# First-layer ReLU merged over a pair of edge groups, with SBUF space rearranged to make room

A Trainium2 kernel in Tile, reviewed for correctness before it was run.

## The reference

~~~python
import numpy as np
import jax
import jax.numpy as jnp
def _softmax(x, axis=-1):
    return jax.nn.softmax(x, axis=axis)
def _gelu(x):
    return jax.nn.gelu(x, approximate=True)
def _silu(x):
    return jax.nn.silu(x)
def _sigmoid(x):
    return jax.nn.sigmoid(x)
def _layernorm(x, axis=-1, eps=1e-05):
    m = jnp.mean(x, axis=axis, keepdims=True)
    v = jnp.var(x, axis=axis, keepdims=True)
    return (x - m) / jnp.sqrt(v + eps)
def _scatter_add(tgt, idx, src, axis=0):
    return tgt.at[idx].add(src)
def _segment_sum(src, seg, n):
    return jax.ops.segment_sum(src, seg, n)
kernel_name = 'mk_gnn_resnorm_d1_gnn_r8_42d599'
def setup_inputs(seed: int=0):
    np.random.seed(seed)
    _w = jnp.asarray
    def _rec_inputs():
        import jax
        import jax.numpy as jnp
        _gk = jax.random.key(seed)
        x = -0.000202 + 1 * jax.random.normal(jax.random.fold_in(_gk, 1), (6250, 128), jnp.float32)
        src = jax.random.randint(jax.random.fold_in(_gk, 2), (100000,), 0, 6250, jnp.int32)
        dst = jnp.minimum((6250 * jax.random.uniform(jax.random.fold_in(_gk, 3), (100000,)) ** 2.0).astype(jnp.int32), 49999)
        _o = jnp.argsort(dst, stable=True)
        src = src[_o]
        dst = dst[_o]
        return (x, src, dst)
    x, src, dst = _rec_inputs()
    def _L0_gnn_setup():
        import jax, jax.numpy as jnp
        import numpy as np
        N_NODES = 6250
        N_EDGES = 100000
        NODE_DIM = 128
        HIDDEN = 256
        def _glorot(key, shape):
            fan_in, fan_out = (shape[0], shape[1])
            lim = np.sqrt(6.0 / (fan_in + fan_out)).astype(np.float32)
            return jax.random.uniform(key, shape, jnp.float32, -lim, lim)
        key = jax.random.key(seed)
        ks = jax.random.split(key, 12)
        node_features = jax.random.normal(ks[0], (N_NODES, NODE_DIM), jnp.float32)
        edge_index = jax.random.randint(ks[1], (2, N_EDGES), 0, N_NODES, jnp.int64)
        return {'node_features': node_features, 'edge_index': edge_index, 'Wm1': _glorot(ks[2], (2 * NODE_DIM, HIDDEN)), 'bm1': jnp.zeros((HIDDEN,), jnp.float32), 'Wm2': _glorot(ks[3], (HIDDEN, HIDDEN)), 'bm2': jnp.zeros((HIDDEN,), jnp.float32), 'Wm3': _glorot(ks[4], (HIDDEN, NODE_DIM)), 'bm3': jnp.zeros((NODE_DIM,), jnp.float32), 'Wn1': _glorot(ks[5], (2 * NODE_DIM, HIDDEN)), 'bn1': jnp.zeros((HIDDEN,), jnp.float32), 'Wn2': _glorot(ks[6], (HIDDEN, NODE_DIM)), 'bn2': jnp.zeros((NODE_DIM,), jnp.float32)}
    _L0_gnn_all = _L0_gnn_setup()
    _L0_gnn_in = {k: v for k, v in _L0_gnn_all.items() if k in ('Wm1', 'bm1', 'Wm2', 'bm2', 'Wm3', 'bm3', 'Wn1', 'bn1', 'Wn2', 'bn2')}
    del _L0_gnn_all
    return {'x': x, 'src': src, 'dst': dst, 'L0_gnn_Wm1': _L0_gnn_in['Wm1'], 'L0_gnn_bm1': _L0_gnn_in['bm1'], 'L0_gnn_Wm2': _L0_gnn_in['Wm2'], 'L0_gnn_bm2': _L0_gnn_in['bm2'], 'L0_gnn_Wm3': _L0_gnn_in['Wm3'], 'L0_gnn_bm3': _L0_gnn_in['bm3'], 'L0_gnn_Wn1': _L0_gnn_in['Wn1'], 'L0_gnn_bn1': _L0_gnn_in['bn1'], 'L0_gnn_Wn2': _L0_gnn_in['Wn2'], 'L0_gnn_bn2': _L0_gnn_in['bn2']}
def reference(x, src, dst, L0_gnn_Wm1, L0_gnn_bm1, L0_gnn_Wm2, L0_gnn_bm2, L0_gnn_Wm3, L0_gnn_bm3, L0_gnn_Wn1, L0_gnn_bn1, L0_gnn_Wn2, L0_gnn_bn2):
    import jax
    import jax.numpy as jnp
    def _L0_gnn_ref(node_features, edge_index, Wm1, bm1, Wm2, bm2, Wm3, bm3, Wn1, bn1, Wn2, bn2):
        import jax, jax.numpy as jnp
        import numpy as np
        N_NODES = 6250
        N_EDGES = 100000
        NODE_DIM = 128
        HIDDEN = 256
        def _glorot(key, shape):
            fan_in, fan_out = (shape[0], shape[1])
            lim = np.sqrt(6.0 / (fan_in + fan_out)).astype(np.float32)
            return jax.random.uniform(key, shape, jnp.float32, -lim, lim)
        num_nodes = node_features.shape[0]
        row, col = (edge_index[0], edge_index[1])
        msg_in = jnp.concatenate([node_features[row], node_features[col]], axis=-1)
        h = jax.nn.relu(msg_in @ Wm1 + bm1)
        h = jax.nn.relu(h @ Wm2 + bm2)
        messages = h @ Wm3 + bm3
        agg = jax.ops.segment_sum(messages, col, num_segments=num_nodes)
        count = jax.ops.segment_sum(jnp.ones((messages.shape[0],), messages.dtype), col, num_segments=num_nodes)
        agg = agg / jnp.clip(count, 1.0)[:, None]
        node_in = jnp.concatenate([node_features, agg], axis=-1)
        upd = jax.nn.relu(node_in @ Wn1 + bn1) @ Wn2 + bn2
        return node_features + upd
    edge_index = jnp.stack([src, dst])
    x = _layernorm(x + _L0_gnn_ref(x, edge_index, L0_gnn_Wm1, L0_gnn_bm1, L0_gnn_Wm2, L0_gnn_bm2, L0_gnn_Wm3, L0_gnn_bm3, L0_gnn_Wn1, L0_gnn_bn1, L0_gnn_Wn2, L0_gnn_bn2), axis=-1)
    return x
_drawn_inputs = setup_inputs
def setup_inputs(seed=0):
    import zlib
    import numpy as np
    out = dict(_drawn_inputs(seed))
    spreads = {'L0_gnn_bm1': (0.0, 0.79),
     'L0_gnn_bm2': (0.0, 0.382),
     'L0_gnn_bm3': (0.0, 0.382),
     'L0_gnn_bn1': (0.0, 0.1),
     'L0_gnn_bn2': (0.0, 0.1)}
    factors = {}
    for name, (base, spread) in spreads.items():
        noise = np.random.default_rng([zlib.crc32(name.encode()), seed]).standard_normal(out[name].shape)
        drawn = base * np.exp(spread * noise) if base else spread * noise
        out[name] = jnp.asarray(drawn.astype(out[name].dtype))
    for name, factor in factors.items():
        out[name] = (out[name] * factor).astype(out[name].dtype)
    return out
~~~

## The kernel before

This version passed the check below.

Parts that the change does not touch are left out, as marked.

~~~python
import math
from contextlib import ExitStack
import concourse.bass as bass
import concourse.tile as tile
from concourse import mybir
from concourse.bass import ds
from concourse.masks import make_identity
from concourse._compat import with_exitstack
F32 = mybir.dt.float32
BF16 = mybir.dt.bfloat16
I32 = mybir.dt.int32
AF = mybir.ActivationFunctionType
ALU = mybir.AluOpType
AX = mybir.AxisListType
ENG = mybir.EngineType
PSUM = bass.MemoryType.PSUM
DRAM = bass.MemoryType.DRAM
P = 128
EPS = 1e-5
NONE = 16384
WN = 32
WB = 21
LATE = 6
QUADS = 42 - LATE
HALVES = 54 - LATE
PAIRS = 80 - LATE
XS = 1
B_FIRST = 4
B_EARLY = 8
B_FROM = 10
# ... lines 31 to 48 left out
):
    nc = tc.nc
    N, D = x.shape
    E = src.shape[0]
    H = wm1.shape[1]
    HC = H // P
    GT = 4
    GE = GT * P
    HE = 2 * P
    NG = -(-E // GE)
    NGF = E // GE
    LAST = E - NGF * GE
    LT = -(-LAST // P)
    NT = -(-N // P)
    NTF = N // P
    NPAD = NT * P
    NQ = 2 * WN
    R = NG // 2
    assert D == P and HC == 2 and NG == NGF + 1 and NG == 2 * R and R <= P and NG % 4 == 0
    assert E % 16 == 0 and (N - 1) + N // 16 * WB + WB < NONE
    assert LT == 2 and N < NONE and GT * WN == P and NTF % 4 == 0 and NT == NTF + 1 and B_EARLY % 4 == 0
    assert N - 1 + WB + 1 <= NPAD and 3 * WB + 1 == NQ
    assert QUADS % 2 == 0 and LATE % 2 == 0 and QUADS < HALVES < PAIRS < R - LATE and (PAIRS - QUADS) % 2 == 0
    NACC = N + WN
    LE = LATE * 2 * GE
    GL = NG - 2 * LATE
    assert (E - LE) % 16 == 0 and GL % 4 == 0
    REGIONS = ((0, QUADS, GT), (QUADS, PAIRS, 2), (PAIRS, R - LATE, 1), (R - LATE, R - 2, GT), (R - 2, R, 2))
    wide_of = [n for r0, r1, n in REGIONS for _ in range(2 * (r1 - r0))]
    unit_at, units = [], 0
    for g in range(NG):
        unit_at.append(units)
        units += GT // wide_of[g]
    const = ctx.enter_context(tc.tile_pool(name="const", bufs=1))
    dram = ctx.enter_context(tc.tile_pool(name="dram", bufs=1, space=DRAM))
    srcT = const.tile([P, NG, GT], I32, name="srcT")
    srcX = const.tile([P, 2 * XS, GT], I32, name="srcX")
    srcP = const.tile([P, 4, GT], I32, name="srcP")
    dloc = const.tile([P, NG, GT], F32, name="dloc")
    starts_i = const.tile([WN + 1, NG * GT], I32, name="starts_i")
    tilei, uniti = starts_i[0:1], starts_i[WN:WN + 1]
    morei = const.tile([1, NG], I32, name="morei")
    again_i = const.tile([1, 1], I32, name="again_i")
    RT = 2 * GT
    least = const.tile([R, RT], F32, name="least")
    ints = const.tile([R, RT + 2], I32, name="ints")
    x_sb = const.tile([P, NT, D], F32, name="x_sb")
    xT = const.tile([P, NT * P], F32, name="xT")
    acc = const.tile([P, HC + 1, NACC], F32, name="acc")
    atab = dram.tile([NT * P, H], F32, name="atab")
    btab = dram.tile([NPAD, 3, H], BF16, name="btab")
    reltab = dram.tile([2, NG, HE], BF16, name="reltab")
    dpad = dram.tile([NG * GE], I32, name="dpad")
    basetab = dram.tile([NG * GT], F32, name="basetab")
    idle = const.tile([P, HE], BF16, name="idle")
    nc.vector.memset(idle, 0.0)
    ident = const.tile([P, P], F32, name="ident")
    make_identity(nc, ident)
    iota_n = const.tile([P, 1, WN], F32, name="iota_n")
    nc.gpsimd.iota(iota_n, pattern=[[0, 1], [1, WN]], base=0, channel_multiplier=0,
                   allow_small_or_imprecise_dtypes=True)
    iota_b = const.tile([P, 1, WN], F32, name="iota_b")
    nc.vector.tensor_copy(iota_b, iota_n)
    nc.vector.memset(iota_b[:, :, WB:], 4.0 * NONE)
    row_i = const.tile([P, 1], I32, name="row_i")
    nc.gpsimd.iota(row_i, pattern=[[0, 1]], base=0, channel_multiplier=1)
    in_pairs = const.tile([R, 1], F32, name="in_pairs")
    in_quads = const.tile([R, 1], F32, name="in_quads")
    in_halves = const.tile([R, 1], F32, name="in_halves")
    late = const.tile([R, 1], F32, name="late")
    nc.vector.tensor_scalar(late, row_i[:R], float(R - LATE), None, op0=ALU.is_ge)
# ... lines 120 to 123 left out
    NB = 2 * P
    pieces = [(max(n0, WN), min(n0 + NB, N)) for n0 in range(0, N, NB)] + [(0, WN)]
    def due_row(n1):
        u = math.sqrt(n1 / N)
        return math.ceil((u + 5.5 * math.sqrt(u * (1 - u) / E)) * E / (2 * GE))
    assert due_row(WN) > LATE
    due = [min(due_row(n1), R) - LATE for _, n1 in pieces[:-1]] + [R]
    ended = const.tile([R, 1], F32, name="ended")
    nc.vector.memset(ended, 0.0)
    made = const.tile([R, 1], F32, name="made")
    nc.vector.tensor_scalar(made, row_i[:R], float(P), float(-P - WB - 1), op0=ALU.mult, op1=ALU.add)
    nc.vector.tensor_scalar(made, made, float(B_FIRST * P - WB - 1), float(N - 1), op0=ALU.max, op1=ALU.min)
    p_i = const.tile([P, 1], I32, name="p_i")
    for h in range(2):
# ... lines 138 to 140 left out
    iota_p = const.tile([P, 1], F32, name="iota_p")
    past = const.tile([P, 1], F32, name="past")
# ... lines 143 to 145 left out
    row_of = const.tile([P, 1], F32, name="row_of")
# ... lines 147 to 152 left out
    eps = const.tile([P, 1], F32, name="eps")
    nc.vector.memset(eps, EPS)
    zero = const.tile([P, 1], F32, name="zero")
    nc.vector.memset(zero, 0.0)
    def load_rows(eng, t, edges):
        row = 2 * GE
        last = (E - LE) // row
        for r0, r1, e in ((0, last // 16 * 16, LE), (last // 16 * 16, last, LE + last // 16 * 16 * row), (R - LATE, R, 0)):
# ... lines 161 to 163 left out
    w1 = const.tile([P, 2, H], F32, name="w1")
    w2 = const.tile([P, HC, H], F32, name="w2")
    w3 = const.tile([P, HC, D], F32, name="w3")
    b1 = const.tile([P, HC], F32, name="b1")
    b2 = const.tile([P, HC], F32, name="b2")
    nb2 = const.tile([P, 1, H], F32, name="nb2")
    b3 = const.tile([P, 1], F32, name="b3")
    b23 = const.tile([P, 1], F32, name="b23")
    bu1 = const.tile([P, HC], F32, name="bu1")
    wu1 = const.tile([P, 2, H], F32, name="wu1")
    wu2 = const.tile([P, HC, D], F32, name="wu2")
    bu2 = const.tile([P, 1, D], F32, name="bu2")
    x_flat = x_sb.rearrange("p t d -> p (t d)")
    NH = GT * (H + 1)
    h2s = [x_flat[:, k * NH:(k + 1) * NH].rearrange("p (j h) -> p j h", j=GT) for k in range(4)]
    SPARE = 4 * NH
    assert SPARE + 2 * 3 * H + 2 * H <= NT * P
# ... lines 181 to 187 left out
    def scratch(at, n, p=P):
        return acc_flat[:p, at:at + n]
    x_rows = [scratch(g * GE, GE).rearrange("p (j d) -> p j d", j=GT) for g in range(2 * XS)]
    x_turned = [scratch((2 * XS + k) * GE, GE) for k in range(2)]
    assert (XS + 1) * 2 * GE <= NACC
    AT = 2 * NACC
    dst_f = scratch(AT + 5 * 2 * GE, 2 * GE, R).rearrange("r (s e) -> r s e", s=2)
    BT = 2 * GE * (XS + 1)
    b_more, b_last = (scratch(BT + k * 2 * H, 2 * H).rearrange("p (t h) -> p t h", t=2) for k in range(2))
# ... lines 197 to 199 left out
    def b_term(t0, pbt, bt, rest, last):
        m = min(2, NT - t0)
        i = t0 % 4
        terms = bt[:, i:i + m]
        if not last:
            nc.scalar.copy(terms[:, :, 0], pbt[:, :m])
            nc.vector.tensor_sub(rest[:, :m], pbt[:, :m], terms[:, :, 0])
            return
        nc.scalar.copy(terms[:, :, 1], rest[:, :m])
        nc.vector.tensor_sub(terms[:, :, 2], rest[:, :m], terms[:, :, 1])
        if i + m == 4 or t0 + m == NT:
            n0 = (t0 - i) * P
# ... lines 212 to 231 left out
    ld = edge.enter_context(tc.tile_pool(name="ld", bufs=4, side="right"))
    halves = [slice(h * NQ, (h + 1) * NQ) for h in range(2)]
    def places(q):
        rb = ld.tile([P, 4, HE], BF16, name="places", bufs=2)
        for h, half in enumerate(halves):
            rows = reltab[h, 4 * q:4 * q + 4].rearrange("(o g) e -> o g e", o=1)
            nc.sync.dma_start(rb[half], rows.to_broadcast([NQ, 4, HE]))
        return rb
    with tc.tile_pool(name="prep", bufs=1) as prep, tc.tile_pool(name="pp", bufs=3, space=PSUM) as pp, tc.tile_pool(
        name="pb", bufs=5, space=PSUM
    ) as pb:
        src_i, dst_i = (scratch(AT + k * 2 * GE, 2 * GE, R).bitcast(I32) for k in range(2))
        real, src_f, rel = (scratch(AT + k * 2 * GE, 2 * GE, R) for k in (2, 3, 4))
        assert AT + 6 * 2 * GE <= 3 * NACC
        tail = (E - LE) % (2 * GE)
        HEAD = 2 * XS * GT
        src_h = prep.tile([HEAD, P], I32, name="src_h")
        src_hf = prep.tile([HEAD, P], F32, name="src_hf")
        nc.vector.memset(src_i[64:, tail:], 0)
        nc.vector.memset(dst_i[64:, tail:], NONE)
        with tc.high_priority():
            nc.scalar.dma_start(w1, wm1.rearrange("(k p) h -> p k h", p=P))
            xb = x[:NTF * P, :].rearrange("(b p i) d -> p b i d", p=P, i=4)
            for i0 in (0, 2):
                nc.sync.dma_start(x_sb[:, i0:i0 + 2, :], xb[:, 0, i0:i0 + 2])
            nc.sync.dma_start(src_h, src[LE:LE + HEAD * P].rearrange("(c p) -> c p", p=P))
            nc.vector.tensor_copy(src_hf, src_h)
            t = 4
            for n in (4, 8, 8, 8, 8, 8):
                n = min(n, NTF - t)
                nc.sync.dma_start(x_sb[:, t:t + n, :].rearrange("p (b i) d -> p b i d", i=4),
                                  xb[:, t // 4:(t + n) // 4])
# ... lines 264 to 269 left out
            nc.sync.dma_start(x_sb[:N - NTF * P, NTF, :], x[NTF * P:, :])
        with nc.allow_non_contiguous_dma(reason="a bias, one value a partition"):
            nc.scalar.dma_start(b1, bm1.rearrange("(c p) -> p c", p=P))
        nc.sync.dma_start(nb2[:, 0, :], bm2.rearrange("(o h) -> o h", o=1).to_broadcast([P, H]))
        nc.sync.dma_start(w2, wm2.rearrange("(k p) h -> p k h", p=P))
        nc.vector.memset(xT[:, N:], 0.0)
        most = prep.tile([R, RT], F32, name="most")
        span_i = prep.tile([R, RT], I32, name="span_i")
        more = prep.tile([R, 2, RT], F32, name="more")
        offs = prep.tile([R, 2, RT], F32, name="offs")
        first_of = prep.tile([R, RT], F32, name="first_of")
        worst = prep.tile([R, 2, 2], F32, name="worst")
        def by_tile(ap):
            return ap.rearrange("r (k e) -> r k e", e=P)
        def index_work():
# ... lines 285 to 288 left out
            yield
            nc.vector.tensor_reduce(most, by_tile(real), AX.X, ALU.max)
            yield
            nc.vector.tensor_tensor(most, most, least, op=ALU.max)
            nc.vector.tensor_sub(most, most, least)
            nc.vector.tensor_scalar(span_i, most, 5.0, 0.0, op0=ALU.subtract, op1=ALU.max)
            nc.vector.tensor_scalar(span_i, span_i, 4, None, op0=ALU.logical_shift_right)
            nc.vector.tensor_copy(more[:, 0], span_i)
# ... lines 297 to 308 left out
            yield
            nc.vector.tensor_tensor(by_tile(rel.bitcast(BF16)[:, :2 * GE]), by_tile(dst_i),
                                    first_of.rearrange("r (k o) -> r k o", o=1).to_broadcast([R, RT, P]),
                                    op=ALU.subtract)
            nc.sync.dma_start(reltab.rearrange("h (r s) e -> r s h e", s=2),
                              rel.bitcast(BF16)[:, :2 * GE].rearrange("r (s h e) -> r s h e", s=2, h=2))
            yield
            for s in range(2):
                nc.vector.tensor_copy(src_f[:, s * GE:(s + 1) * GE].rearrange("r (u q e) -> r u q e", u=GT, q=GT),
                                      src_i[:, s * GE:(s + 1) * GE].rearrange("r (q u e) -> r u q e", q=GT, u=GT))
            yield
            over = more[:, 1]
            nc.vector.tensor_add(over, most, quad)
            nc.vector.tensor_add(first_of, most, pair)
            nc.vector.scalar_tensor_tensor(over, over, float(WB - WN), first_of, op0=ALU.add, op1=ALU.max)
            nc.vector.tensor_scalar(over, over, float(WB - 1), None, op0=ALU.subtract)
            nc.vector.scalar_tensor_tensor(over, quad, -1.0, over, op0=ALU.mult, op1=ALU.max)
            nc.vector.scalar_tensor_tensor(over, pair, -1.0, over, op0=ALU.mult, op1=ALU.max)
            nc.vector.tensor_scalar(first_of, least, ended, -1.0, op0=ALU.subtract, op1=ALU.mult)
            nc.vector.tensor_tensor(over, over, first_of, op=ALU.max)
            nc.vector.scalar_tensor_tensor(first_of, most, 1.0 - WN, least, op0=ALU.add, op1=ALU.add)
            nc.vector.scalar_tensor_tensor(over, first_of, late, over, op0=ALU.mult, op1=ALU.max)
            nc.vector.tensor_reduce(worst, more.rearrange("r t (s j) -> r t s j", s=2), AX.X, ALU.max)
            nc.vector.tensor_scalar(worst[:, 1], worst[:, 1], 0.0, 1.0, op0=ALU.max, op1=ALU.min)
            nc.vector.tensor_copy(ints[:, :RT], least)
            nc.vector.scalar_tensor_tensor(ints[:, RT:], worst[:, 0], 1.0, worst[:, 1], op0=ALU.add, op1=ALU.mult)
# ... lines 335 to 347 left out
        BLOCKS = -(-NT // 4)
        a_rows = [scratch(NACC + k * GT * H, GT * H).rearrange("p (i h) -> p i h", i=GT) for k in range(NACC // (GT * H))]
        def heads():
            ph = pp.tile([P, HEAD], F32, name="ph", tag="pp")
# ... lines 352 to 358 left out
        def products(t0, m, k):
            pbt = pb.tile([P, 2, H], F32, name="pbt")
# ... lines 361 to 370 left out
        def turn(t0):
            m = min(4, NT - t0)
            pt = pp.tile([P, 4, P], F32, name="pt", tag="pp")
# ... lines 374 to 381 left out
        def source_columns(s):
            ps = pp.tile([P, GT, R], F32, name="ps", tag="pp")
            for j in range(GT):
                nc.tensor.transpose(ps[:, j, :], src_f[:, s * GE + j * P:s * GE + (j + 1) * P], ident[:R, :R])
            nc.vector.tensor_copy(srcT.rearrange("p (r s) j -> p s j r", s=2)[:, s], ps)
        def x_turn(g):
            px, xt = pp.tile([P, GT * P], F32, name="px", tag="pp"), x_turned[g % 2]
# ... lines 389 to 392 left out
        busy = pp.tile([P, 2, HE], F32, name="busy", tag="pp")
        for k in range(14):
            nc.tensor.matmul(busy[:, k % 2], idle[:, :P], idle, start=True, stop=True)
        turn(0)
        heads()
        for k in range(4):
            nc.tensor.matmul(busy[:, k % 2], idle[:, :P], idle, start=True, stop=True)
        work = index_work()
        early = []
        for i in range(BLOCKS):
            tiles = range(4 * i, min(4 * i + 4, NT), 2)
            rows = a_rows[i % len(a_rows)]
            for n, t0 in enumerate(tiles):
                if n == (i == 0) and i + 1 < BLOCKS:
# ... lines 407 to 428 left out
    def late_loads():
        nc.sync.dma_start(w3, wm3.rearrange("(k p) h -> p k h", p=P))
        nc.sync.dma_start(wu1, wn1.rearrange("(k p) h -> p k h", p=P))
        with nc.allow_non_contiguous_dma(reason="a bias, one value a partition"):
            nc.sync.dma_start(b2, bm2.rearrange("(c p) -> p c", p=P))
            nc.sync.dma_start(b3, bm3.rearrange("(c p) -> p c", p=P))
            nc.sync.dma_start(bu1, bn1.rearrange("(c p) -> p c", p=P))
        nc.sync.dma_start(wu2, wn2.rearrange("(k p) h -> p k h", p=P))
    with edge, tc.tile_pool(name="wk", bufs=2) as wk, tc.tile_pool(name="banks", bufs=8, space=PSUM) as banks:
        h2s.append(wk.tile([P, GT, H + 1], F32, name="h2_more", bufs=1))
        for t in h2s:
            nc.vector.memset(t[:, :, H:], 1.0)
        def bank():
            return banks.tile([P, 2, H], F32, name="bank")
        def flat_bank():
            return bank().rearrange("p t h -> p (t h)")
        def gather(idx):
            ag = ld.tile([P, GT, H], F32, name="rows")
            for j in range(GT):
                nc.gpsimd.indirect_dma_start(
                    out=ag[:, j, :], out_offset=None, in_=atab[:, :],
                    in_offset=bass.IndirectOffsetOnAxis(ap=idx[:, j:j + 1], axis=0))
            return ag
        def fetch(firsts, nk):
            bw = ld.tile([P, 2, H], BF16, name="terms", bufs=6)
            for j in range(0, len(firsts), 2 // nk):
                terms = btab[ds(firsts[j], WB + 1)].rearrange("n c h -> (n c) h")
                nc.sync.dma_start(bw[halves[j // 2], j % 2, :], terms[:NQ])
            return bw
        def hot_rows(rb):
            oht = wk.tile([P, 2, HE], BF16, name="oht")
            nc.vector.tensor_scalar(oht, rb, iota_p, None, op0=ALU.is_equal)
            return oht
        def hot_nodes(dl, ng, iota):
            oh = wk.tile([P, 2, GT, WN], F32, name="oh", bufs=6)
            nc.vector.tensor_tensor(oh[:, :ng].rearrange("p g j n -> p (g j) n"),
                                    iota.to_broadcast([P, ng * GT, WN]),
                                    dl.rearrange("p (j o) -> p j o", o=1).to_broadcast([P, ng * GT, WN]),
                                    op=ALU.is_equal)
            return oh
        quarters = [slice(q * WN, (q + 1) * WN) for q in range(GT)]
        def open_layers(ags, nts, xs=None):
            ph = [bank().rearrange("p g (c e) -> p g c e", c=HC) for _ in range(max(nts))]
            for i, nt in enumerate(nts):
                for c in range(HC):
                    if xs is not None:
                        for q in range(nt):
                            nc.tensor.matmul(ph[q][:, i, c], w1[:, 0, c * P:(c + 1) * P], xs[i][:, q * P:(q + 1) * P],
                                             start=(i == 0 and c == 0), stop=False, skip_group_check=True)
                        continue
                    for u in range(GT):
                        for q in range(nt):
                            nc.tensor.matmul(ph[q][:, i, c, u * WN:(u + 1) * WN],
                                             ags[i][quarters[q], u, c * P:(c + 1) * P],
                                             ident[quarters[q], quarters[q]], is_transpose=True,
                                             start=(i == 0 and c == 0 and u == 0), stop=False, skip_group_check=True)
            return ph
        def first_layer(ph, i, bw, oht, nt, nk):
            for c in range(HC):
                for k in range(2):
                    for h in range(nt // 2):
                        nc.tensor.matmul(ph[2 * h + k][:, i, c], bw[halves[h], k % nk, c * P:(c + 1) * P],
                                         oht[halves[h], k * P:(k + 1) * P], start=False, stop=True,
                                         skip_group_check=True)
            h1 = wk.tile([P, HC, GE], F32, name="h1", bufs=3)
            for q in range(nt):
                for c in range(HC):
                    nc.scalar.activation(h1[:, c, q * P:(q + 1) * P], ph[q][:, i, c], AF.Relu, bias=b1[:, c:c + 1])
            return h1
        def second_layer(h1, h2, nt):
            for j0 in range(0, nt, 2):
                ph2 = bank()
                for j in range(j0, j0 + 2):
                    for c in range(HC):
                        nc.tensor.matmul(ph2[:, j - j0, :], h1[:, c, j * P:(j + 1) * P],
                                         w2[:, c, :], start=(c == 0), stop=(c == HC - 1))
                nc.vector.tensor_tensor(h2[:, j0:j0 + 2, :H], ph2, nb2.to_broadcast([P, 2, H]), op=ALU.max)
                if j0 == 0:
                    add_some()
        def sums(banks):
            pgs = []
            for windows in banks:
                pg = flat_bank()
                for t in range(max(map(len, windows))):
                    for w, tiles in enumerate(windows):
                        oh, h2 = tiles[t]
                        nc.tensor.matmul(pg[w * WN:(w + 1) * WN, :H + 1], oh, h2, start=(t == 0),
                                         stop=(t == len(tiles) - 1), skip_group_check=True)
                pgs.append(pg)
            return pgs
        def part_of(pgs, nts):
            part = wk.tile([P, 2, H + 1], F32, name="part", bufs=1)
            for i, (pg, nt) in enumerate(zip(pgs, nts)):
                nc.scalar.copy(part[:nt * WN, i], pg[:nt * WN, :H + 1])
            return part
        def turned(part, nts):
            pts = [flat_bank()[:, :2 * (HC + 1) * NQ].rearrange("p (g c q) -> p g c q", g=2, q=NQ) for _ in range(2)]
            for i, nt in enumerate(nts):
                for c in range(HC + 1):
                    for h in range(nt // 2):
                        rows = (part[halves[h], i, c * P:(c + 1) * P] if c < HC
                                else part[halves[h], i, H:].to_broadcast([NQ, P]))
# ... lines 531 to 533 left out
        adds = []
        def add_up(pts, firsts, nts):
            for h in range(2):
                for i in range(len(nts)):
                    for j in range(2 * h, min(2 * h + 2, nts[i])):
                        k = j % 2 * WN
                        adds.append((acc[:, :, ds(firsts[i][j], WN)], pts[h][:, i, :, k:k + WN]))
        def add_some(n=GT):
            for window, pt in adds[:n]:
# ... lines 543 to 550 left out
        NP = NG // 2
        NTS = [LT if g == GL - 1 else GT for g in range(NG)]
        st = {}
        def nk_of(g):
            return 1 if g < 2 * HALVES or g >= GL else 2
        def make_hot(p):
            ohts[p] = hot_rows(rels[p // 2][:, 2 * (p % 2):2 * (p % 2) + 2])
            make_nodes(p)
        def make_nodes(p):
            ohs[p] = hot_nodes(dloc[:, 2 * p:2 * p + 2, :].rearrange("p g j -> p (g j)"), 2, iota_n)
        def units_of(g):
            q, n = g // 2, wide_of[g]
            tiles = [(ohs[q][:, g % 2, j, :], h2s[g % len(h2s)][:, j, :]) for j in range(NTS[g])]
            return [tiles[j:j + n] for j in range(0, NTS[g], n)]
        PIECE = -(-NACC // 8)
        clears = [acc[:, c, k * PIECE:min((k + 1) * PIECE, NACC)] for c in reversed(range(HC + 1)) for k in range(8)]
        def clear(n):
            for k in range(n):
                if k % 2:
                    nc.scalar.copy(clears[0], zero.to_broadcast(list(clears[0].shape)))
                else:
                    nc.vector.memset(clears[0], 0.0)
                clears.pop(0)
        def shape_of(k):
            n0, n1 = pieces[k]
            n = 1 if n1 == N or n1 - n0 == WN else 2
            return n1 - n0, n, (n1 - n0) // n
        def strided(ap, k):
            w, n, r = shape_of(k)
            return ap.rearrange("p (n i) -> p i n", i=n)
        def x_of(k):
# ... lines 582 to 585 left out
            part = slice((n0 - at) // 4, (n1 - at) // 4)
            if n1 - n0 == WN:
                return xT[:, at:at + 2 * NB].rearrange("p (q n) -> p q n", q=4)[:, :, part]
            return xT[:, at:at + 2 * NB].rearrange("p (j i n) -> p i j n", j=2, i=2)[:, :, :, part]
# ... lines 590 to 592 left out
        def node_stage(k, apart):
            n0, n1 = pieces[k]
            w, n, r = shape_of(k)
            xr = wk.tile([P, 2, D], F32, name="xr")
# ... lines 597 to 633 left out
            y = wk.tile([P, 2, D], F32, name="y")
            nc.vector.tensor_add(y[:r, :n], xr[:r, :n], pot[:r, :n])
            stats = wk.tile([P, 2, 6], F32, name="stats")
            mv = wk.tile([P, 2, 2], F32, name="mv")
# ... lines 638 to 640 left out
            sd = wk.tile([P, 2], F32, name="sd")
# ... lines 642 to 644 left out
            rs = wk.tile([P, 2], F32, name="rs")
            nc.vector.reciprocal(rs[:r, :n], sd[:r, :n])
            sh = wk.tile([P, 2], F32, name="sh")
            nc.vector.scalar_tensor_tensor(sh[:r, :n], mv[:r, :n, 0], -1.0, rs[:r, :n], op0=ALU.mult, op1=ALU.mult)
            for i in range(n):
                nc.scalar.activation(y[:r, i, :], y[:r, i, :], AF.Identity, bias=sh[:r, i:i + 1], scale=rs[:r, i:i + 1])
            yield
            nc.sync.dma_start(rows_of(out, k), y[:r, :n, :])
        def sources(g):
            return srcP[:, g % 4, :] if g > 4 and g % 2 else srcT[:, g, :]
        def pace(g):
            return srcP[:, g % 4, :], srcT[:, g, :]
        ohs, ohts, rels, jobs = {}, {}, {}, {}
        for r0, r1, n in REGIONS:
            m = GT if n == GT or n == 2 and r1 == PAIRS else 2
# ... lines 660 to 662 left out
        B_STEPS = B_FROM + 2 * (NT - B_EARLY) + 2
        added = {g: at + (3 if at < NG else 1) for at, gs in jobs.items() for k in gs for g in k}
        begins, step = {}, B_STEPS
        for k, r in enumerate(due):
            step = max(step, max(added[g] for g in range(min(2 * r, NG))))
            begins[step] = k
            step += 2
        assert max(begins) < NG + 7
        nodes, terms, rows = [], {}, {}
        def turn_sums(turning, at):
            if turning:
# ... lines 674 to 676 left out
                if at > NG:
                    add_some(len(adds))
        def late_weights():
            late_loads()
            none = wk.tile([16, (NG * GE - E) // 16], I32, name="none", bufs=1)
            nc.vector.memset(none, NONE)
            for to, rows in ((dpad[E - LE:GL * GE], none), (dpad[:E - LE], dst[LE:]), (dpad[GL * GE:], dst[:LE])):
                nc.sync.dma_start(to.rearrange("(p e) -> p e", p=16),
                                  rows if rows is none else rows.rearrange("(p e) -> p e", p=16))
            nc.sync.dma_start(bu2[:, 0, :], bn2.rearrange("(o h) -> o h", o=1).to_broadcast([P, D]))
        def made_weights():
            most_more = wk.tile([1, 1], F32, name="most_more", bufs=1)
            nc.vector.tensor_reduce(most_more, morei, AX.X, ALU.max)
            nc.vector.tensor_scalar(again_i, most_more, 1.0, None, op0=ALU.min)
            pb3 = bank().rearrange("p t h -> p (t h)")[:, :1]
# ... lines 692 to 695 left out
        rels[0] = first_places
        next_four, opened = [], []
        def first_step():
            opened[:] = open_layers(None, NTS[:2], [xts.pop(0), xts.pop(1)])
            ohts[0] = hot_rows(rels[0][:, :2])
            for h in range(2):
                pd = flat_bank()[:, :GT * R].rearrange("p (j r) -> p j r", j=GT)
                for j in range(GT):
                    nc.tensor.transpose(pd[:, j, :], dst_f[:, h, j * P:(j + 1) * P], ident[:R, :R])
                nc.scalar.copy(dloc.rearrange("p (r s) j -> p s j r", s=2)[:, h], pd)
            make_nodes(0)
            for t0, rest in zip(range(B_FIRST, B_EARLY, 2), (b_more, b_last)):
# ... lines 708 to 716 left out
        def node_step(k):
            if k in begins:
                nodes.append(node_stage(begins[k], begins[k] + 2 < len(pieces)))
            nodes[:] = [stage for stage in nodes if next(stage, nodes) is not nodes]
        def job_of(k, turning):
            if k in jobs:
                gs = jobs.pop(k)
                units_now = [[w for i in ks for w in units_of(i)] for ks in gs]
                nws = [len(u) for u in units_now]
                pgs = sums(units_now)
                turning = turn_sums(turning, k)
                turning = part_of(pgs, nws), [ks[0] for ks in gs], nws
            return turning
        for g in range(-4, NG + 14, 2):
            for i in range(g + 4, min(g + 6, NG)):
                terms[i] = fetch(load_bases(tilei[0:1, i * GT:(i + 1) * GT], NTS[i], ENG.SP), nk_of(i))
            if g < -2:
                continue
            if (g + 2) % 4 == 0 and g + 6 < NG:
                rels[(g + 6) // 4] = places((g + 6) // 4)
            if g < 0:
                continue
            if g >= NG:
                turning = turn_sums(turning, g)
            if g == 0:
                first_step()
            if 0 < g < NG:
                opened[:] = open_layers([rows.pop(k) for k in (g, g + 1)], NTS[g:g + 2])
            for k in (g, g + 1):
                if k < NG:
                    s = st[k] = {}
                    s["h1"] = first_layer(opened, k % 2, terms.pop(k), ohts[k // 2][:, k % 2], NTS[k], nk_of(k))
                    if k == 0:
                        next_rows()
                    if k == 2:
                        nc.scalar.copy(*pace(5))
                    if 2 * XS <= k + 2 < NG:
                        rows[k + 2] = gather(sources(k + 2))
            if g + 2 < NG:
                make_hot(g // 2 + 1)
            if g < NG:
                turning = turn_sums(turning, g)
            for k in (g, g + 1):
                if k > NG + 1:
                    turning = turn_sums(turning, k)
                if 0 <= k - 1 < NG:
                    second_layer(st.pop(k - 1)["h1"], h2s[(k - 1) % len(h2s)], NTS[k - 1])
                if k < NG:
                    node_step(k)
                else:
                    turning = job_of(k, turning)
                if k % 2 == 0 and 2 <= k and k + 5 < NG:
                    nc.vector.tensor_copy(*pace(k + 5))
                if k >= NG:
                    node_step(k)
            if g < NG:
                turning = job_of(g, turning)
            if g < 6:
                clear(8)
            if g == 0:
                more_rows()
            t0 = B_EARLY + (g - B_FROM) // 2
# ... lines 779 to 788 left out
            if g == NG + 2:
                with tc.high_priority():
                    again = nc.values_load(
                        again_i[0:1, 0:1], min_val=0, max_val=1,
                        skip_runtime_bounds_check_because="0 or 1, by its computation")
        assert not st and not adds and not jobs and not turning and not clears and not xts and not terms and not rows
        assert not nodes
        turns.close()
        order.close()
        dpad_row = dpad.rearrange("(o e) -> o e", o=1)
        with tc.If(again > 0, preferred_fallthrough_block=True, label="again"):
            with tc.For_i(0, NG, 1) as g:
# ... lines 801 to 803 left out
                dcol = wk.tile([P, GT], I32, name="dcol", bufs=1)
                bcol = wk.tile([P, GT], F32, name="bcol", bufs=1)
                dl = wk.tile([P, GT], F32, name="dl", bufs=1)
                db = wk.tile([P, HE], I32, name="db", bufs=1)
                with nc.allow_non_contiguous_dma(reason="a destination a partition"):
                    nc.sync.dma_start(dcol, dpad[ds(g * GE, GE)].rearrange("(j p) -> p j", p=P))
                for h, half in enumerate(halves):
                    nc.sync.dma_start(db[half], dpad_row[:, ds(g * GE + h * HE, HE)].to_broadcast([NQ, HE]))
                nc.sync.dma_start(bcol, basetab.rearrange("(o t) -> o t", o=1)[:, ds(g * GT, GT)].to_broadcast([P, GT]))
                nc.vector.tensor_sub(dl, dcol, bcol)
                with tc.For_i(0, more, 1):
                    idx = wk.tile([P, GT], I32, name="idx")
                    nc.vector.tensor_copy(idx, srcT[:, ds(g, 1), :].rearrange("p o j -> p (o j)"))
                    pbc = wk.tile([P, 2], F32, name="pbc")
                    for h, half in enumerate(halves):
                        nc.vector.tensor_scalar(pbc[half], bcol[half, 2 * h:2 * h + 2], iota_p[half], None, op0=ALU.add)
                    ti = wk.tile([1, GT], I32, name="ti")
                    nc.vector.tensor_scalar_min(ti, tilei[0:1, ds(g * GT, GT)], float(N - 1))
                    ag, bw = gather(idx), fetch(load_bases(ti, GT, ENG.SP), 2)
                    oht = wk.tile([P, 2, HE], BF16, name="oht")
                    for k in range(2):
                        nc.vector.tensor_scalar(oht[:, 0, k * P:(k + 1) * P], db[:, k * P:(k + 1) * P], pbc[:, k:k + 1],
                                                None, op0=ALU.is_equal)
                    oh = hot_nodes(dl, 1, iota_b)
                    h1 = first_layer(open_layers([ag], [GT]), 0, bw, oht[:, 0], GT, 2)
                    second_layer(h1, h2s[0], GT)
                    part = part_of(sums([[[(oh[:, 0, j, :], h2s[0][:, j, :])] for j in range(GT)]]), [GT])
                    add_up(turned(part, [GT]), [load_bases(ti, GT, ENG.DVE)], [GT])
                    add_some()
                    for t, by in ((tilei[0:1, ds(g * GT, GT)], float(WB)), (bcol, float(WB)), (dl, -float(WB))):
                        nc.vector.tensor_scalar(t, t, by, None, op0=ALU.add)
            for k in range(len(pieces)):
                for _ in node_stage(k, False):
                    pass
_INS = ['x', 'src', 'dst', 'L0_gnn_Wm1', 'L0_gnn_bm1', 'L0_gnn_Wm2', 'L0_gnn_bm2', 'L0_gnn_Wm3',
        'L0_gnn_bm3', 'L0_gnn_Wn1', 'L0_gnn_bn1', 'L0_gnn_Wn2', 'L0_gnn_bn2']
_OUTS = [((6250, 128), 'float32')]
def kernel(**inputs):
    import numpy as _np
    import concourse.bacc as _bacc
# ... lines 844 to 848 left out
    for name in _INS:
        a = _np.ascontiguousarray(inputs[name])
        arrays[f"in_{name}_dram"] = a
        args.append(nc.dram_tensor(f"in_{name}_dram", a.shape, _mybir.dt.from_np(a.dtype), kind="ExternalInput").ap())
    for i, (shape, dtype) in enumerate(_OUTS):
        dt = _mybir.dt.from_np(_np.dtype(dtype))
        args.append(nc.dram_tensor(f"out_{i}_dram", shape, dt, kind="ExternalOutput").ap())
    with _tile.TileContext(nc) as tc:
        kernel_body(tc, *args)
    r = _run(nc, [arrays], core_ids=[0])
    got = tuple(r.results[0][f"out_{i}_dram"] for i in range(len(_OUTS)))
    return got[0]
~~~

## The change

The kernel opens the first layer for two edge groups at a time, and both groups share PSUM banks. The change takes the ReLU out of `first_layer` into `first_relus`, where one ScalarE activation per bank and half of H covers both groups, so the fixed cost per activation is paid half as often. The wider `h1` needs more SBUF. The space comes from storing `dloc` as BF16, moving `idle` into the `prep` pool, and giving `oh` five buffers in place of six.

~~~diff
--- before.py
+++ after.py
@@ -83,9 +83,9 @@
     dram = ctx.enter_context(tc.tile_pool(name="dram", bufs=1, space=DRAM))
     srcT = const.tile([P, NG, GT], I32, name="srcT")
     srcX = const.tile([P, 2 * XS, GT], I32, name="srcX")
     srcP = const.tile([P, 4, GT], I32, name="srcP")
-    dloc = const.tile([P, NG, GT], F32, name="dloc")
+    dloc = const.tile([P, NG, GT], BF16, name="dloc")
     starts_i = const.tile([WN + 1, NG * GT], I32, name="starts_i")
     tilei, uniti = starts_i[0:1], starts_i[WN:WN + 1]
     morei = const.tile([1, NG], I32, name="morei")
     again_i = const.tile([1, 1], I32, name="again_i")
@@ -99,10 +99,8 @@
     btab = dram.tile([NPAD, 3, H], BF16, name="btab")
     reltab = dram.tile([2, NG, HE], BF16, name="reltab")
     dpad = dram.tile([NG * GE], I32, name="dpad")
     basetab = dram.tile([NG * GT], F32, name="basetab")
-    idle = const.tile([P, HE], BF16, name="idle")
-    nc.vector.memset(idle, 0.0)
     ident = const.tile([P, P], F32, name="ident")
     make_identity(nc, ident)
     iota_n = const.tile([P, 1, WN], F32, name="iota_n")
     nc.gpsimd.iota(iota_n, pattern=[[0, 1], [1, WN]], base=0, channel_multiplier=0,
@@ -244,8 +242,10 @@
         real, src_f, rel = (scratch(AT + k * 2 * GE, 2 * GE, R) for k in (2, 3, 4))
         assert AT + 6 * 2 * GE <= 3 * NACC
         tail = (E - LE) % (2 * GE)
         HEAD = 2 * XS * GT
+        idle = prep.tile([P, HE], BF16, name="idle")
+        nc.vector.memset(idle, 0.0)
         src_h = prep.tile([HEAD, P], I32, name="src_h")
         src_hf = prep.tile([HEAD, P], F32, name="src_hf")
         nc.vector.memset(src_i[64:, tail:], 0)
         nc.vector.memset(dst_i[64:, tail:], NONE)
@@ -459,9 +459,9 @@
             oht = wk.tile([P, 2, HE], BF16, name="oht")
             nc.vector.tensor_scalar(oht, rb, iota_p, None, op0=ALU.is_equal)
             return oht
         def hot_nodes(dl, ng, iota):
-            oh = wk.tile([P, 2, GT, WN], F32, name="oh", bufs=6)
+            oh = wk.tile([P, 2, GT, WN], F32, name="oh", bufs=5)
             nc.vector.tensor_tensor(oh[:, :ng].rearrange("p g j n -> p (g j) n"),
                                     iota.to_broadcast([P, ng * GT, WN]),
                                     dl.rearrange("p (j o) -> p j o", o=1).to_broadcast([P, ng * GT, WN]),
                                     op=ALU.is_equal)
@@ -489,13 +489,17 @@
                     for h in range(nt // 2):
                         nc.tensor.matmul(ph[2 * h + k][:, i, c], bw[halves[h], k % nk, c * P:(c + 1) * P],
                                          oht[halves[h], k * P:(k + 1) * P], start=False, stop=True,
                                          skip_group_check=True)
-            h1 = wk.tile([P, HC, GE], F32, name="h1", bufs=3)
-            for q in range(nt):
+        def first_relus(ph, nts):
+            n = len(nts)
+            h1 = wk.tile([P, HC, 2, GE], F32, name="h1")
+            for q in range(max(nts)):
                 for c in range(HC):
-                    nc.scalar.activation(h1[:, c, q * P:(q + 1) * P], ph[q][:, i, c], AF.Relu, bias=b1[:, c:c + 1])
-            return h1
+                    g0 = sum(q >= nt for nt in nts)
+                    nc.scalar.activation(h1[:, c, g0:n, q * P:(q + 1) * P], ph[q][:, g0:n, c], AF.Relu,
+                                         bias=b1[:, c:c + 1])
+            return [h1[:, :, i] for i in range(n)]
         def second_layer(h1, h2, nt):
             for j0 in range(0, nt, 2):
                 ph2 = bank()
                 for j in range(j0, j0 + 2):
@@ -743,25 +747,26 @@
             if 0 < g < NG:
                 opened[:] = open_layers([rows.pop(k) for k in (g, g + 1)], NTS[g:g + 2])
             for k in (g, g + 1):
                 if k < NG:
-                    s = st[k] = {}
-                    s["h1"] = first_layer(opened, k % 2, terms.pop(k), ohts[k // 2][:, k % 2], NTS[k], nk_of(k))
+                    first_layer(opened, k % 2, terms.pop(k), ohts[k // 2][:, k % 2], NTS[k], nk_of(k))
                     if k == 0:
                         next_rows()
                     if k == 2:
                         nc.scalar.copy(*pace(5))
                     if 2 * XS <= k + 2 < NG:
                         rows[k + 2] = gather(sources(k + 2))
+            if g < NG:
+                st[g], st[g + 1] = first_relus(opened, NTS[g:g + 2])
             if g + 2 < NG:
                 make_hot(g // 2 + 1)
             if g < NG:
                 turning = turn_sums(turning, g)
             for k in (g, g + 1):
                 if k > NG + 1:
                     turning = turn_sums(turning, k)
                 if 0 <= k - 1 < NG:
-                    second_layer(st.pop(k - 1)["h1"], h2s[(k - 1) % len(h2s)], NTS[k - 1])
+                    second_layer(st.pop(k - 1), h2s[(k - 1) % len(h2s)], NTS[k - 1])
                 if k < NG:
                     node_step(k)
                 else:
                     turning = job_of(k, turning)
@@ -824,9 +829,11 @@
                     for k in range(2):
                         nc.vector.tensor_scalar(oht[:, 0, k * P:(k + 1) * P], db[:, k * P:(k + 1) * P], pbc[:, k:k + 1],
                                                 None, op0=ALU.is_equal)
                     oh = hot_nodes(dl, 1, iota_b)
-                    h1 = first_layer(open_layers([ag], [GT]), 0, bw, oht[:, 0], GT, 2)
+                    ph = open_layers([ag], [GT])
+                    first_layer(ph, 0, bw, oht[:, 0], GT, 2)
+                    h1, = first_relus(ph, [GT])
                     second_layer(h1, h2s[0], GT)
                     part = part_of(sums([[[(oh[:, 0, j, :], h2s[0][:, j, :])] for j in range(GT)]]), [GT])
                     add_up(turned(part, [GT]), [load_bases(ti, GT, ENG.DVE)], [GT])
                     add_some()
~~~

## The check

The check is the build for the chip, then a run in the instruction-level simulator with its race detector on. The run must end, and the outputs must be finite and agree with the reference within bounds. The ways it can end:

A. it passes
B. a data race: two accesses to the same memory (SBUF, PSUM or DRAM) that nothing orders, a PSUM bank conflict among them
C. a semaphore race: a wait that different increments can meet, or an increment or clear that is not ordered with a wait and can change what the wait sees
D. deadlock or hang: instructions wait on each other for ever, whether the build finds the cycle, the simulator stops, or the run times out
E. NaN or inf turns up in an output or on the way
F. wrong values: finite, but they differ from the reference by more than the check allows
G. a read of memory that was never written or still holds another tile's data, or an access out of bounds
H. the build refuses the kernel: no space, an operand or instruction that the hardware rules do not allow, or a check of the builder such as low-precision accumulation
I. the chip stops the program with an error

## The review, before the run

**Short group in `first_relus` (least trust).** With E = 100000 and GE = 512, NG = 196, LAST = 160 and LT = 2. LATE = 6 gives GL = 184, so `NTS = [LT if g == GL - 1 else GT ...]` puts the 2 at g = 183. That index is odd, so the pair opened at g = 182 has `nts = [4, 2]`: the short group is second.

`open_layers` allocates `max(nts)` = 4 banks. For i = 0 it writes ph[0..3]; for i = 1, `for q in range(nt)` writes only ph[0] and ph[1]. `first_layer` does the same, since `for h in range(nt // 2)` runs once for i = 1. So ph[2][:, 1] and ph[3][:, 1] are never written in these tiles.

`first_relus` computes `g0 = sum(q >= nt for nt in nts)` and uses `g0:n`.
- At q = 0 and 1, g0 = 0 and the slice is 0:2, which is right.
- At q = 2 and 3, g0 = 1 and the slice is 1:2. That selects group 183, which has no such tile, and drops group 182, which does.

The formula is right only if the short group comes first. Two bad reads follow:
- The activation reads `ph[2][:, 1:2, 0]`, bytes of a rotating bank that still belong to an earlier `bank` tile. The bank's start matmul clears written bits but writes no data there.
- `second_layer(st.pop(182), ...)` has nt = 4 and reads `h1[:, c, 0, 256:512]`, which no activation wrote in this `h1` tile.

The old code looped `range(nt)` per group and had neither read. The loop over g is static Python, so this trip always runs. The simulator refuses a read of an earlier tile's bytes, so the PSUM read should stop it.

**Other pairs and the `again` loop.** Every other pair has nts = [4, 4], so g0 = 0. Both sides of the activation are [P, 2, 128]. The repeat loop passes [GT], so n = 1 and g0 = 0, and only half 0 of `h1` is written and read. Safe.

**`h1` slots.** The pool default is 2. In iteration g, `first_relus` fills the new pair while `second_layer(g-1)` still reads the previous pair. Two pairs are live and two slots suffice, so no deadlock.

**PSUM banks.** In the [4, 4] pairs the four `ph` banks were already held until group g+1's ReLUs, so moving group g's ReLUs later keeps none longer. ScalarE reads after the PE writes through Tile's dependencies on the same bank tile. No new race or collision.

**`oh` with 5 buffers.** A job over four groups ends in the iteration that has just built the next pair. `h2s` holds five groups, which bounds how far back a job reaches. At most four pairs are live. Safe.

**`dloc` in BF16.** Only equality with `iota_n` (0..31) matters. Integers up to 256 are exact in BF16, and a larger value cannot round down into 0..31. VectorE computes internally in FP32, and existing code already mixes input dtypes in `tensor_tensor`. The write is a plain ScalarE copy, with no low-precision accumulation. Safe.

**`idle` in `prep`.** The visible uses are the `busy` matmuls inside the `prep` block. The memset precedes them. Safe unless an omitted line uses it later.

**SBUF space.** `h1` goes from 3 × 4096 to 2 × 8192 bytes per partition, +4096. Savings are 1568 (`dloc`), 512 (`idle`) and 1024 (`oh`), 3104 in all. Net +992 bytes on a kernel near the limit of about 208 KiB that the Trainium skill's SBUF page gives. The visible tiles fit, but the node-stage lines are partly omitted, so a refusal for space stays possible.

**Numerics elsewhere.** Bias `b1[:, c:c + 1]` is per partition and the same for both groups. Unchanged.

Chances: A 4%, B 2%, C 1%, D 2%, E 3%, F 6%, G 71%, H 10%, I 1%.

Forecast: G

## The result

The version read memory that it had not written, or went out of bounds.

~~~text
RuntimeError: Attempt to read data for psum tensor bank_20280 (id: 1058) accessed memory that's potentially conflicting with
  - bank_20214 (line 442, id: 1051)
~~~

## The repair

A later version passed the same check. Against the failing version:

~~~diff
--- before.py
+++ after.py
@@ -489,20 +489,20 @@
                     for h in range(nt // 2):
                         nc.tensor.matmul(ph[2 * h + k][:, i, c], bw[halves[h], k % nk, c * P:(c + 1) * P],
                                          oht[halves[h], k * P:(k + 1) * P], start=False, stop=True,
                                          skip_group_check=True)
         def first_relus(ph, nts):
             n = len(nts)
             h1 = wk.tile([P, HC, 2, GE], F32, name="h1")
             for q in range(max(nts)):
                 for c in range(HC):
-                    g0 = sum(q >= nt for nt in nts)
-                    nc.scalar.activation(h1[:, c, g0:n, q * P:(q + 1) * P], ph[q][:, g0:n, c], AF.Relu,
+                    m = sum(q < nt for nt in nts)
+                    nc.scalar.activation(h1[:, c, :m, q * P:(q + 1) * P], ph[q][:, :m, c], AF.Relu,
                                          bias=b1[:, c:c + 1])
             return [h1[:, :, i] for i in range(n)]
         def second_layer(h1, h2, nt):
             for j0 in range(0, nt, 2):
                 ph2 = bank()
                 for j in range(j0, j0 + 2):
                     for c in range(HC):
                         nc.tensor.matmul(ph2[:, j - j0, :], h1[:, c, j * P:(j + 1) * P],
                                          w2[:, c, :], start=(c == 0), stop=(c == HC - 1))
~~~

## Why

**Which trip goes wrong.** E = 100000 and GE = 512 give NG = 196 and LAST = 160, so LT = 2. With LATE = 6, GL = 184. The list `NTS = [LT if g == GL - 1 else GT for g in range(NG)]` therefore holds one 2, at group 183. The static loop takes groups in even-odd pairs, so at g = 182 the pair has `nts = [4, 2]`, with the short group second. Every other pair is [4, 4].

**What is written.** `open_layers` takes `max(nts)` = 4 banks. For i = 0 it writes `ph[0]` to `ph[3]`. For i = 1, `for q in range(nt)` stops at `ph[1]`. `first_layer` also stops there, since `for h in range(nt // 2)` runs once. So `ph[2][:, 1]` and `ph[3][:, 1]` receive no data in these tiles. The `start=` matmul of group 182 in each bank clears written bits over the bank but stores nothing in group 183's half.

**What is read.** The faulty line is `g0 = sum(q >= nt for nt in nts)`, used as `g0:n`.
- At q = 0 and 1, g0 = 0 and both groups are read, correctly.
- At q = 2 and 3, one of the two groups has ended, so g0 = 1. The slice 1:2 is group 183, the one that has no such tile. Group 182, which has it, is skipped.

The line counts ended groups and drops that many from the front, but the ended group is at the back.

**The message.** In code order the first bad read is at q = 2, c = 0. The activation reads bytes of its `bank` tile that the tile never wrote and that an earlier `bank` tile last held. That matches a read for `bank_20280` that conflicts with `bank_20214`. Counted from the listing, line 442 is the `return banks.tile(...)` in `bank()`. All PSUM tiles of this stage come from it, so the message does not say what the earlier tile was for, nor whether the refused read was q = 2 or q = 3.

**A second read waited behind it.** `second_layer(st.pop(182), ...)` has nt = 4 and reads columns 256 to 511 of half 0 of `h1`. No activation of that trip wrote them. The run stopped earlier, so this is not run.

**The repair.** `m = sum(q < nt for nt in nts)` counts the groups that still have tile q, and `:m` takes them from the front. At q = 2 and 3 this gives 0:1, group 182. Every PSUM byte read was written by the pair, and every part of `h1` that `second_layer` reads is written. The upper half of `h1` for group 183 stays unwritten, but `second_layer` with nt = 2 does not touch it. For [4, 4] and [4] the slices are the same as before.

This cures the fault, because it computes the missing values as well as removing the stale read. It relies on the short group being last in its pair; with [2, 4] it would be wrong in the mirror case (not run).

**Unrelated lines.** The repair's diff leaves the BF16 `dloc`, `idle` in `prep`, the five `oh` buffers and the two-slot double-width `h1` untouched, and that version passed. They have nothing to do with the failure, and the space they need is there.

## On a chip

Yes, very probably: by the Trainium skill's PSUM page, bytes that a clearing matmul does not write keep their old data and stay readable, so ScalarE would read stale data into an unused part of `h1` without an error. The real harm, by the code, is that tiles 2 and 3 of group 182 would be computed from whatever the reused `h1` slot held, which gives wrong messages for up to 256 edges. This was not run on a chip, and nothing shown says how far the output would move.

## The review in hindsight

The review named the fault, the trip and the letter. The deciding step was to work out the one pair that is not [4, 4]: it found "the short group is second" from NG, LATE and GL, then evaluated `g0` at each q and compared the slice with what `open_layers` and `first_layer` had written.

It also ranked the outcomes rightly. The same line leaves part of `h1` unwritten, which could suggest NaN or wrong values, but the PSUM read comes first in code order and the simulator refuses it.

Its remaining doubt, a refusal for lack of SBUF with a net growth of 992 bytes, was fair given the omitted lines. The repaired version keeps the same allocations and passed, which closes it.

## What to carry to other kernels

When per-group loops are merged into one instruction over several groups, list every ragged combination that really occurs and evaluate the merged slice for each trip. Check both directions: that each element the slice reads was written, and that each element a later stage reads is still produced. A count of members gives the right slice only if it is taken from the end where those members sit. A matmul that clears a PSUM bank's written bits does not write the columns it leaves out.
